# A change to a kernel

A Trainium2 kernel in raw Bass for eight cores. Each change is traced through the code before it is run; then its result is given, and at the end why.

## The inputs

From the reference program:

~~~python
kernel_name = 'mk_prb_d1_jaxref_1024_6a1c0f'
def setup_inputs(seed: int = 0):
    np.random.seed(seed)
    _w = jnp.asarray
    def _L0_attn_setup():
        import math
        import jax, jax.numpy as jnp
        import numpy as np
        H = 16
        def get_alibi_slopes(n):
            def pow2_slopes(n):
                start = 2 ** (-2 ** (-(math.log2(n) - 3)))
                return [start * start ** i for i in range(n)]
            if math.log2(n).is_integer():
                return pow2_slopes(n)
            c = 2 ** math.floor(math.log2(n))
            return pow2_slopes(c) + get_alibi_slopes(2 * c)[0::2][:n - c]
        def alibi_bias(num_heads, L, dtype=jnp.float32):
            slopes = jnp.asarray(get_alibi_slopes(num_heads), dtype=dtype)
            pos = jnp.arange(L)
            rel = (pos[None, :] - pos[:, None]).astype(dtype)
            bias = slopes[:, None, None] * rel[None, :, :]
            causal = pos[None, :] <= pos[:, None]
            return jnp.where(causal[None, :, :], bias, -jnp.inf)
        key = jax.random.key(seed)
        ks = jax.random.split(key, 4)
        D = 1024
        B, L = (2, 2048)
        s_in = 1.0 / math.sqrt(D)
        return {'x': jax.random.normal(ks[0], (B, L, D), dtype=jnp.float32), 'w_in': jax.random.normal(ks[1], (D, 3 * D), dtype=jnp.float32) * s_in, 'b_in': jnp.zeros((3 * D,), dtype=jnp.float32), 'w_out': jax.random.normal(ks[2], (D, D), dtype=jnp.float32) * s_in, 'b_out': jnp.zeros((D,), dtype=jnp.float32)}
    _L0_attn_in = _L0_attn_setup()
    def _L0_ffn_setup():
        import jax, jax.numpy as jnp
        import numpy as np
        HIDDEN = 1024
        INNER = 4096
        def _weight_quant(w):
            scale = 1.0 / jnp.clip(jnp.mean(jnp.abs(w)), 1e-05)
            wq = jnp.clip(jnp.round(w * scale), -1.0, 1.0) / scale
            return w + jax.lax.stop_gradient(wq - w)
        def _act_quant(x):
            scale = 127.0 / jnp.clip(jnp.max(jnp.abs(x), axis=-1, keepdims=True), 1e-05)
            xq = jnp.clip(jnp.round(x * scale), -128.0, 127.0) / scale
            return x + jax.lax.stop_gradient(xq - x)
        def _bitlinear(x, w):
            return jnp.einsum('bsi,oi->bso', _act_quant(x), _weight_quant(w))
        key = jax.random.key(seed)
        k0, k1, k2, k3 = jax.random.split(key, 4)
        x = jax.random.normal(k0, (4, 2048, HIDDEN), dtype=jnp.float32)
        w_gate = jax.random.normal(k1, (INNER, HIDDEN), dtype=jnp.float32) / np.sqrt(HIDDEN)
        w_up = jax.random.normal(k2, (INNER, HIDDEN), dtype=jnp.float32) / np.sqrt(HIDDEN)
        w_down = jax.random.normal(k3, (HIDDEN, INNER), dtype=jnp.float32) / np.sqrt(INNER)
        return {'x': x, 'w_gate': w_gate, 'w_up': w_up, 'w_down': w_down}
    _L0_ffn_in = _L0_ffn_setup()
    _d = {
        "L0_attn_x": _L0_attn_in["x"],
        "L0_attn_w_in": _L0_attn_in["w_in"],
        "L0_attn_b_in": _L0_attn_in["b_in"],
        "L0_attn_w_out": _L0_attn_in["w_out"],
        "L0_attn_b_out": _L0_attn_in["b_out"],
        "L0_ffn_w_gate": _L0_ffn_in["w_gate"],
        "L0_ffn_w_up": _L0_ffn_in["w_up"],
        "L0_ffn_w_down": _L0_ffn_in["w_down"],
    }
    _x0 = _d["L0_attn_x"]
    _d["L0_attn_x"] = jax.random.normal(jax.random.fold_in(jax.random.key(seed), 1), (8, 2048, 1024), dtype=_x0.dtype)
    del _x0
    return _d
~~~

## The kernel

This version passes the check below. Parts that the changes do not touch are left out, as marked.

~~~python
import contextlib
import numpy as np
import ml_dtypes
import concourse.bass as bass
import concourse.mybir as mybir
from concourse.bass_utils import run_bass_kernel_spmd
BFNP = ml_dtypes.bfloat16
F32 = mybir.dt.float32
BF16 = mybir.dt.bfloat16
F8 = mybir.dt.float8e4
I32 = mybir.dt.int32
AF = mybir.ActivationFunctionType
ALU = mybir.AluOpType
AX = mybir.AxisListType
L, D, H, DH, INNER = 2048, 1024, 16, 64, 4096
NT, ND, NO = L // 128, D // 128, INNER // 128
NB = 6
LAG = 12
MAGIC = float(np.float32(1.5 * 2 ** 23))
# ... lines 20 to 47 left out
        of = [st for st in steps if st["j"] == j]
# ... lines 49 to 69 left out
CHUNK_N = {chunk: n for n, chunk in enumerate(CHUNKS)}
# ... lines 71 to 79 left out
def attn_order():
# ... lines 81 to 111 left out
    for s in range(8):
        total, done, projs = len(keyss[(s, 0)]) + len(keyss[(s, 1)]), 0, 0
# ... lines 114 to 147 left out
def step_counts():
    at, n = {}, dict(score=0, exp=0, mask=0, pv=0)
    ring = [0, 0]
    for ev in ORDER:
# ... lines 152 to 161 left out
        elif ev[0] == "pv":
            n["pv"] += 1
            at[ev[1:]]["pv"] = n["pv"]
    return at
AT = step_counts()
def gate_codes_at():
    last = max(n for n, ev in enumerate(ORDER) if ev[0] == "proj")
    used = [CHUNK_N[ev] for ev in ORDER[:last] if ev[0] in ("abs", "code")]
    return max(used) + NB + 2
MG_AT = gate_codes_at()
def make_consts():
    kl = np.arange(128, dtype=np.float64)
    eb = np.zeros((128, N_EB), dtype=np.float32)
    for (h, delta), c in EB_COLS.items():
# ... lines 176 to 181 stand in the diff
        self.n = 0
    def inc(self, ins, by=1):
        ins.then_inc(self.sem, by)
        self.n += by
    def settled(self, e):
        e.wait_ge(self.sem, self.n)
class Kernel:
    def __init__(self):
# ... lines 190 to 192 left out
        self.x = d("x", [L, D], F32, kind="ExternalInput").ap()
        self.w_in = d("w_in", [D, 3 * D], F32, kind="ExternalInput").ap()
        self.b_in = d("b_in", [3 * D], F32, kind="ExternalInput").ap()
        self.w_out = d("w_out", [D, D], F32, kind="ExternalInput").ap()
        self.b_out = d("b_out", [D], F32, kind="ExternalInput").ap()
        self.w_gate = d("w_gate", [INNER, D], F32, kind="ExternalInput").ap()
        self.w_up = d("w_up", [INNER, D], F32, kind="ExternalInput").ap()
        self.w_down = d("w_down", [D, INNER], F32, kind="ExternalInput").ap()
        self.y = d("y", [L, D], F32, kind="ExternalOutput").ap()
# ... lines 202 to 210 stand in the diff
        self.c_m01 = nc.inline_tensor(m01_np, name="c_m01")
        self.c_id = nc.inline_tensor(id_np, name="c_id")
        self.wsrc = [self.w_gate.rearrange("(t p) f -> t p f", p=128),
                     self.w_up.rearrange("(t p) f -> t p f", p=128),
                     self.w_down.rearrange("(t p) (s f) -> s t p f", p=128, s=4)]
        self.wdst = [w.rearrange("(t p) f -> t p f", p=128) for w in (self.s_mg, self.s_mu, self.s_md)]
        self.memory()
        self.signals()
    def memory(self):
        nc = self.nc
        ar = nc.alloc_sbuf_tensor("ar", [128, 106416], BF16)
        def b(off, cols, parts=128):
            return ar[0:parts, off:off + cols]
# ... lines 224 to 229 left out
        self.dq1, self.dq2, self.dqg, self.dqu, self.ddq = (f(o + 32 * i, NT) for i in range(5))
        o += 160
        self.b_qk = f(o, 16)
        self.wsv = [f(o + 32 + 2 * i, 1) for i in range(3)]
# ... lines 234 to 240 left out
        self.rstd, self.shift, self.amax, self.qs, self.var = (f(o + 194 + 32 * i, NT) for i in range(5))
        self.nmv = [f(o + 386 + 2 * i, 1) for i in range(3)]
        o += 394
# ... lines 244 to 252 stand in the diff
        QK = WO + 8192
        WK = QK + 8192
        PB = WK + 4096
        OU = PB + 4096
        RB = OU + 8192
# ... lines 258 to 271 stand in the diff
        self.afm = [b(A + 2048 * c, 2048) for c in range(ND)]
        self.wo = b(WO, 8192)
        self.v_sb = b(V, NT * 1040)
# ... lines 275 to 277 left out
        self.p_sb = [[b(PB + 2048 * l + 512 * i, 512) for i in range(4)] for l in range(2)]
        self.o_un = [f(OU + 4096 * l, 2048, 65) for l in range(2)]
        self.rbc = [f(RB + 2048 * l, 1024, 64) for l in range(2)]
        self.oacc = [f(QK + 2048 * i, 1024) for i in range(4)]
        self.mg = b(X, 16384)
        self.mu = b(V, 16384)
        self.md = b(A, 16384)
        self.h2 = [f(WO, 4096), f(QK, 4096)]
# ... lines 286 to 292 stand in the diff
        self.P = [nc.alloc_psum_tensor(f"pb{i}", [128, 512], F32) for i in range(8)]
    def signals(self):
# ... lines 295 to 308 stand in the diff
            e.wait_ge(self.act["act_abs"], 32 * w + i + 1)
        else:
            e.wait_ge(self.dve["dve_code"], 32 * w + i + 1)
    def chunk_landed(self, e, n):
        e.wait_ge(self.d["d_w%d" % (n % NB)], 16 * (n // NB + 1))
    def sync(self, e):
        self.loaded = self.stored = 0
        xv = self.x.rearrange("(t p) d -> t p d", p=128)
        nv = self.s_n.rearrange("(t p) f -> t p f", p=128)
        for t in range(2):
            e.dma_start(out=self.xt[t], in_=xv[t]).then_inc(self.d["d_x%d" % t], 16)
        e.dma_start(out=self.ident, in_=self.c_id[:]).then_inc(self.d["d_id"], 16)
        for t in range(2, 4):
            e.dma_start(out=self.xt[t], in_=xv[t]).then_inc(self.d["d_x%d" % t], 16)
        e.dma_start(out=self.eb, in_=self.c_eb[:]).then_inc(self.d["d_const"], 16)
        e.dma_start(out=self.m01, in_=self.c_m01[:]).then_inc(self.d["d_const"], 16)
        for t in range(2, NT + 2):
            e.wait_ge(self.dve["dve_nb"], t - 1)
            if t < NT - 2:
                e.dma_start(out=self.xt[(t + 2) % 4], in_=xv[t + 2]).then_inc(self.d["d_x%d" % ((t + 2) % 4)], 16)
            e.dma_start(out=nv[t - 2], in_=self.nb[t % 2].bitcast(I32)).then_inc(self.d["d_n%d" % (t % 2)], 16)
            self.sp_loads(e, max(0, min(t - 8, NB)))
        for q in range(4):
            self.sp_loads(e, min(N_ATTN, MG_AT + 3 * q))
            if q == 0:
# ... lines 334 to 340 stand in the diff
        e.wait_ge(self.d["d_n1"], 16 * 8)
        for t in range(4):
            self.sp_nT(e, t)
        self.sp_codes_stored(e, 64)
        e.wait_ge(self.pe["pe_pv"], self.N_PV)
        e.wait_ge(self.d["d_rbc"], 32 * 16)
        for q in range(4):
            self.sp_wT(e, self.mu, self.s_mu, q, "d_muT")
        self.sp_loads(e, N_ATTN + NB)
        av = self.s_acc.rearrange("(t p) d -> t p d", p=128)
        for t in range(NT + LAG - 1):
            if t < 3:
                self.sp_loads(e, N_ATTN + 8 * (t + 2))
            elif t < 11:
                self.sp_loads(e, N_ATTN + 32 + 4 * (t - 2))
            if t + 4 < NT:
                self.sp_nT(e, t + 4)
            if t in (5, 7, 9, 11):
                k = (t - 5) // 2
# ... lines 360 to 380 stand in the diff
                        e.wait_ge(self.d["d_acc%d" % i], 16 * 4)
                else:
# ... lines 383 to 388 stand in the diff
                self.chunk_read(e, n - NB)
                kind, w, c = CHUNKS[n - NB]
                if kind == "code":
                    self.sp_codes(e, 32 * w + c + 1)
            _, w, c = CHUNKS[n]
            src = self.wsrc[w][c] if w < 2 else self.wsrc[w][c // 8, c % 8]
# ... lines 395 to 410 stand in the diff
        nv = self.s_n.rearrange("(t b i) (w q k) -> t q i w b k", b=4, i=32, q=4, k=32)
        for q in range(4):
# ... lines 413 to 420 stand in the diff
        for t in range(2):
            self.pe_xT(e, t)
        e.wait_ge(self.d["d_bias"], 32)
        for t in range(NT):
            if t + 2 < NT:
                self.pe_xT(e, t + 2)
            e.wait_ge(self.act["act_xT"], t + 1)
            for half in range(2):
                k = 2 * t + half
                if t == 0:
                    e.wait_ge(self.d["d_wv"], 16 * (half + 1))
                if k >= 4:
                    e.wait_ge(self.act["act_vout"], k - 3)
                for c in range(ND):
                    e.matmul(self.P[k % 4][:], self.xnfm[:, 2048 * c + 128 * t:2048 * c + 128 * t + 128],
# ... lines 436 to 442 left out
        e.wait_ge(self.act["act_vout"], 2 * NT)
        e.wait_ge(self.d["d_const"], 32)
        for ev in ORDER:
# ... lines 446 to 451 left out
            elif ev[0] == "mean":
# ... lines 453 to 455 left out
        for t in range(NT):
            if t % 8 == 0:
                e.wait_ge(self.dve["dve_norm"], 30 if t == 0 else 32)
            for half in range(2):
                k = 2 * t + half
                if t >= 2:
                    e.wait_ge((self.act["act_out"], self.dve["dve_out"])[half], t - 1)
                for c in range(ND):
                    e.matmul(self.P[2 + k % 4][:], self.afm[c][:, 128 * t:128 * t + 128],
                             self.wo[:, 1024 * c + 512 * half:1024 * c + 512 * half + 512],
# ... lines 466 to 476 stand in the diff
                for codes, sem, landed in ((mg, "pe_gate", ("d_mgT", 64)), (mu, "pe_up", ("d_muT", 64))):
                    if t == 0:
                        e.wait_ge(self.d[landed[0]], landed[1])
                    for oc in range(8):
# ... lines 481 to 488 stand in the diff
                            self.pe_sum(e, 2)
                        if t == 4 and sem == "pe_gate" and oc == 6:
                            self.pe_bcast(e, 2)
            s = t - LAG
            if s >= 0:
# ... lines 494 to 506 stand in the diff
        e.wait_ge(self.gp["gp_xb"], t + 1)
        if t >= 2:
            e.wait_ge(self.act["act_xT"], t - 1)
        bank = self.P[4 + t % 2][:].bitcast(BF16)
        for c in range(ND):
            ins = e.transpose(bank[:, 128 * c:128 * c + 128], self.xb[t % 2][:, 128 * c:128 * c + 128], self.ident)
        ins.then_inc(self.pe["pe_xT"], 1)
    def pe_ring(self, e, g):
        if g < 6:
            e.wait_ge(self.act["act_out"], NT)
            e.wait_ge(self.dve["dve_out"], NT)
            return
        t, i = divmod(g - 6, 16)
# ... lines 520 to 523 left out
    def pe_sum(self, e, w):
        e.wait_ge(self.dve["dve_wsum"], w + 1)
        e.matmul(self.P[6][0:1, 0:1], self.accs[:, 32:33], self.ones_col, start=True, stop=True).then_inc(self.pe["pe_wsum"], 1)
# ... lines 527 to 534 left out
    def pe_proj(self, e, hp, k, half):
# ... lines 536 to 546 left out
        for c in range(4 * half, 4 * half + 4):
            ins = e.matmul(self.P[proj_bank(hp, qk)][:], self.wqk[hp % 2][:, 1024 * qk + 128 * c:1024 * qk + 128 * c + 128],
                           self.xnfm[:, 2048 * c + 512 * tc:2048 * c + 512 * tc + 512],
                           start=(c == 0), stop=(c == ND - 1))
        if half == 1:
            ins.then_inc(self.pe["pe_qk"], 1)
    def pe_score(self, e, key):
        hp, qh, loc, j, ki = key
        st = PLAN[(head(hp, loc), qh)][(j, ki)]
        at = AT[key]
# ... lines 557 to 565 left out
    def pe_pv(self, e, key):
        hp, qh, loc, j, ki = key
        st = PLAN[(head(hp, loc), qh)][(j, ki)]
        at = AT[key]
        e.wait_ge(self.act["act_exp"], at["exp"])
        if at["mask"]:
            e.wait_ge(self.dve["dve_mask"], at["mask"])
# ... lines 573 to 579 left out
    def scalar(self, e):
        e.wait_ge(self.dve["dve_own"], 1)
        for i in range(NT + 4):
# ... lines 583 to 585 left out
            if 1 <= i <= NT:
# ... lines 587 to 589 left out
                e.activation(out=self.xt[t % 4], in_=self.xn[t % 2], func=AF.Identity,
                             scale=self.qs[:, t:t + 1], bias=self.magic).then_inc(self.act["act_y"], 1)
                e.wait_ge(self.pe["pe_xT"], t + 1)
                e.copy(out=self.xnfm.rearrange("p (c t) -> p c t", c=ND)[:, :, 128 * t:128 * t + 128],
                       in_=self.P[4 + t % 2][:].bitcast(BF16).rearrange("p (c t) -> p c t", c=ND)).then_inc(self.act["act_xT"], 1)
            if i >= 4:
                t = i - 4
                for half in range(2):
# ... lines 598 to 600 left out
                    e.copy(out=self.v_sb[:, o:o + 520].rearrange("p (h d) -> p h d", d=65)[:, :, 0:64],
                           in_=self.P[k % 4][:].rearrange("p (h d) -> p h d", d=64)).then_inc(self.act["act_vout"], 1)
            if i < NT:
                e.wait_ge(self.dve["dve_rstd"], i + 1)
                if i >= 2:
                    e.wait_ge(self.dve["dve_amax"], i - 1)
                    e.wait_ge(self.gp["gp_xb"], i - 1)
                    e.wait_ge(self.act["act_y"], i - 1)
# ... lines 609 to 619 left out
        for t in range(NT + 1):
            if t < NT:
# ... lines 622 to 624 left out
                e.copy(out=self.oacc[t % 4][:, 0:512], in_=self.P[2 + 2 * (t % 2)][:]).then_inc(self.act["act_out"], 1)
# ... lines 626 to 630 left out
        for t in range(NT):
# ... lines 632 to 636 left out
            for oc in range(8):
                e.wait_ge(self.pe["pe_gate"], 8 * t + oc + 1)
                e.activation(out=self.h2[t % 2][:, 512 * oc:512 * oc + 512], in_=self.P[(16 * t + oc) % 6][:], func=AF.Silu,
                             scale=self.dqg[:, t:t + 1]).then_inc(self.act["act_silu"], 1)
                if t < 4:
                    self.act_abs(e, 2, 8 * t + oc)
    def act_abs(self, e, w, r):
        n = CHUNK_N[("abs", w, r)]
        self.chunk_landed(e, n)
        if r == 0 and w > 0:
# ... lines 647 to 653 stand in the diff
        st = PLAN[(head(hp, loc), qh)][(j, ki)]
        at = AT[key]
        h = head(hp, loc)
        e.wait_ge(self.pe["pe_score"], at["score"])
        if self.pv_of_buffer[key]:
            e.wait_ge(self.pe["pe_pv"], self.pv_of_buffer[key])
        for q0, q1, delta in st["exps"]:
            col = EB_COLS[(h, delta)]
            ins = e.activation(out=self.p_sb[loc][at["ring"]][:, q0 - 512 * j:q1 - 512 * j],
                               in_=self.P[at["bank"]][0:128, q0 - st["wlo"]:q1 - st["wlo"]],
                               func=AF.Exp, bias=self.eb[:, col:col + 1])
        ins.then_inc(self.act["act_exp"], 1)
    def vector(self, e):
        own = self.own = Sig(self.dve["dve_own"])
        e.memset(self.magic, MAGIC)
# ... lines 669 to 672 left out
        own.inc(e.memset(self.ones_row, 1.0))
        for i in range(NT + 2):
            if i < NT:
                self.dve_stats(e, i)
            if 1 <= i <= NT:
                self.dve_amax(e, i - 1)
            if i < NT:
# ... lines 680 to 696 stand in the diff
                own.settled(e)
            if i >= 8 and i % 4 == 0:
                self.dve_qk(e, 0, i // 2 - 4)
# ... lines 700 to 702 left out
        for ev in ORDER:
            if ev[0] == "score":
                self.dve_mask(e, ev[1:])
            elif ev[0] == "proj":
                if ev[3] == 1:
                    self.dve_qk(e, ev[1], ev[2])
            elif ev[0] == "evac":
# ... lines 710 to 714 left out
                e.tensor_copy(out=self.o_un[loc][:, 512 * j:512 * j + 512],
                              in_=self.P[HBANK[self.chain[(hp, loc, j)] % 3]][0:65, :]).then_inc(self.dve["dve_evac"], 1)
# ... lines 717 to 725 left out
        for t in range(NT):
# ... lines 727 to 729 left out
            e.tensor_copy(out=self.oacc[t % 4][:, 512:1024], in_=self.P[3 + 2 * (t % 2)][:]).then_inc(self.dve["dve_out"], 1)
# ... lines 731 to 734 left out
        own.inc(e.tensor_scalar(out=self.dqg, in0=self.dq1, scalar1=self.mav[0], scalar2=1.0 / STEP, op0=ALU.mult, op1=ALU.mult))
        own.inc(e.tensor_scalar(out=self.dqu, in0=self.dq1, scalar1=self.mav[1], scalar2=1.0 / STEP, op0=ALU.mult, op1=ALU.mult))
# ... lines 737 to 751 left out
    def dve_nmul(self, e, i, loc):
        c0 = 1024 * (i % 2)
        e.wait_ge(self.d["d_rbc"], 32 * (i + 1))
        e.wait_ge(self.dve["dve_evac"], 4 * (i + 1))
        e.tensor_tensor(out=self.afm[SEQ[i // 2]][64 * loc:64 * loc + 64, c0:c0 + 1024], in0=self.o_un[loc][0:64, c0:c0 + 1024],
                        in1=self.rbc[loc], op=ALU.mult).then_inc(self.dve["dve_norm"], 1)
    def dve_stats(self, e, t):
        own = self.own
# ... lines 760 to 763 left out
        own.inc(e.bn_aggr(out=self.mv, in_=self.bst))
# ... lines 765 to 767 left out
    def dve_rstd(self, e, t):
        own, a, v = self.own, self.ln, self.var[:, t:t + 1]
        rs = self.rstd[:, t:t + 1]
        e.wait_ge(self.act["act_sqrt"], t + 1)
        own.inc(e.reciprocal(out=rs, in_=rs))
        own.settled(e)
        own.inc(e.scalar_tensor_tensor(out=a, in0=rs, scalar=v, in1=rs, op0=ALU.mult, op1=ALU.mult))
        own.settled(e)
        own.inc(e.tensor_scalar(out=a, in0=a, scalar1=-0.5, scalar2=1.5, op0=ALU.mult, op1=ALU.add))
        own.settled(e)
        own.inc(e.tensor_tensor(out=rs, in0=rs, in1=a, op=ALU.mult))
        own.settled(e)
        e.scalar_tensor_tensor(out=self.shift[:, t:t + 1], in0=self.mv[:, 0:1], scalar=-1.0, in1=rs,
                               op0=ALU.mult, op1=ALU.mult).then_inc(self.dve["dve_rstd"], 1)
    def dve_amax(self, e, t):
        own = self.own
        amax, qs = self.amax[:, t:t + 1], self.qs[:, t:t + 1]
        e.wait_ge(self.act["act_xn"], t + 1)
        e.reduce_max(out=amax, in_=self.xn[t % 2], axis=AX.X, apply_absolute_value=True).then_inc(self.dve["dve_amax"], 1)
        e.wait_ge(self.dve["dve_amax"], t + 1)
        own.inc(e.tensor_scalar_max(out=amax, in0=amax, scalar1=1e-5))
        own.settled(e)
        own.inc(e.tensor_scalar_mul(out=self.dq1[:, t:t + 1], in0=amax, scalar1=1.0 / 127.0))
        own.inc(e.reciprocal(out=qs, in_=amax))
        own.settled(e)
        e.tensor_scalar_mul(out=qs, in0=qs, scalar1=127.0).then_inc(self.dve["dve_qs"], 1)
    def dve_up(self, e, t):
        hs = self.h2[t % 2]
        for oc in range(8):
            e.wait_ge(self.pe["pe_up"], 8 * t + oc + 1)
            e.wait_ge(self.act["act_silu"], 8 * t + oc + 1)
            e.scalar_tensor_tensor(out=hs[:, 512 * oc:512 * oc + 512], in0=self.P[(16 * t + 8 + oc) % 6][:],
                                   scalar=self.dqu[:, t:t + 1], in1=hs[:, 512 * oc:512 * oc + 512],
                                   op0=ALU.mult, op1=ALU.mult).then_inc(self.dve["dve_h"], 1)
            if 4 <= t < 12 and oc % 2 == 1:
                self.dve_code(e, 2, 4 * (t - 4) + oc // 2)
    def dve_quant(self, e, t):
        own, hs = self.own, self.h2[t % 2]
        s = self.st[:, 2 + t % 2:3 + t % 2]
        e.wait_ge(self.dve["dve_h"], 8 * t + 8)
        own.inc(e.reduce_max(out=s, in_=hs, axis=AX.X, apply_absolute_value=True))
        own.settled(e)
        own.inc(e.tensor_scalar_max(out=s, in0=s, scalar1=1e-5))
        own.settled(e)
        own.inc(e.tensor_scalar_mul(out=self.dq2[:, t:t + 1], in0=s, scalar1=1.0 / 127.0))
        own.inc(e.reciprocal(out=s, in_=s))
        own.settled(e)
        own.inc(e.tensor_scalar_mul(out=s, in0=s, scalar1=127.0))
        own.settled(e)
        own.inc(e.tensor_scalar(out=hs, in0=hs, scalar1=s, scalar2=MAGIC, op0=ALU.mult, op1=ALU.add))
        own.settled(e)
        if t == 0:
            e.wait_ge(self.dve["dve_norm"], 32)
# ... lines 821 to 836 stand in the diff
        own.inc(e.tensor_tensor(out=self.acc[par], in0=self.acc[par], in1=self.xr[par], op=ALU.add))
        own.settled(e)
        if s >= 2:
# ... lines 840 to 847 stand in the diff
        e.wait_ge(self.act["act_abs"], 32 * (w + 1))
        e.reduce_sum(out=a[:, 32:33], in_=a[:, 0:32], axis=AX.X).then_inc(self.dve["dve_wsum"], 1)
    def dve_mean(self, e, w):
        own, a = self.own, self.accs
        e.wait_ge(self.pe["pe_wsum"], w + 1)
        own.inc(e.tensor_scalar_mul(out=a[0:1, 33:34], in0=self.P[6][0:1, 0:1], scalar1=1.0 / (4096.0 * 1024)))
        own.settled(e)
        own.inc(e.tensor_scalar_max(out=a[0:1, 33:34], in0=a[0:1, 33:34], scalar1=1e-5))
        own.settled(e)
        e.reciprocal(out=a[0:1, 34:35], in_=a[0:1, 33:34]).then_inc(self.dve["dve_wrec"], 1)
        e.wait_ge(self.pe["pe_wbc"], w + 1)
        own.inc(e.tensor_copy(out=self.mav[w], in_=self.P[6][0:128, 2:3]))
        own.inc(e.tensor_scalar_mul(out=self.nmv[w], in0=self.P[6][0:128, 2:3], scalar1=-1.0))
        e.tensor_scalar_mul(out=self.wsv[w], in0=self.P[6][0:128, 3:4], scalar1=STEP).then_inc(self.dve["dve_wsv"], 1)
        own.settled(e)
        e.wait_ge(self.dve["dve_wsv"], w + 1)
    def dve_code(self, e, w, c):
        own, n, done = self.own, CHUNK_N[("code", w, c)], 32 * w + c
        self.chunk_landed(e, n)
        if done:
            e.wait_ge(self.dve["dve_code"], done)
# ... lines 869 to 880 stand in the diff
        at = AT[key]
        if not at["mask"]:
            return
        pbuf = self.p_sb[loc][at["ring"]]
        e.wait_ge(self.act["act_exp"], at["exp"])
        m = st["mask"] - 512 * j
        e.tensor_tensor(out=pbuf[:, m:m + 128], in0=pbuf[:, m:m + 128], in1=self.m01,
                        op=ALU.mult).then_inc(self.dve["dve_mask"], 1)
    def dve_qk(self, e, hp, k):
        tc, qk = divmod(k, 2)
        par = hp % 2
        e.wait_ge(self.pe["pe_qk"], 8 * hp + k + 1)
        bank, bias = self.P[proj_bank(hp, qk)], self.b_qk[:, 8 * qk + SEQ[hp]:8 * qk + SEQ[hp] + 1]
        if qk == 0:
            e.tensor_scalar(out=self.q_fm[par][:, 512 * tc:512 * tc + 512], in0=bank[:], scalar1=self.qscale,
                            scalar2=bias, op0=ALU.mult, op1=ALU.add).then_inc(self.dve["dve_qk"], 1)
        else:
            e.tensor_scalar(out=self.k_fm[par][:, 512 * tc:512 * tc + 512], in0=bank[:], scalar1=bias,
                            scalar2=None, op0=ALU.add).then_inc(self.dve["dve_qk"], 1)
    def gpsimd(self, e):
        for half in range(2):
            e.dma_start(out=self.wv.rearrange("p (c f) -> p c f", c=ND)[:, :, 512 * half:512 * half + 512],
                        in_=self.w_in[:, 2 * D + 512 * half:2 * D + 512 * half + 512].rearrange("(c p) f -> p c f", p=128)).then_inc(self.d["d_wv"], 16)
        e.dma_start(out=self.bv_row, in_=self.b_in[2 * D:3 * D][None, :]).then_inc(self.d["d_bias"], 16)
        e.dma_start(out=self.bo_row, in_=self.b_out[None, :]).then_inc(self.d["d_bias"], 16)
# ... lines 906 to 917 stand in the diff
                    in_=self.w_out.rearrange("(c p) f -> p c f", p=128)).then_inc(self.d["d_wo"], 16)
        for ev in ORDER:
            if ev[0] == "load":
                self.gp_wqk(e, ev[1])
            elif ev[0] == "nsum":
# ... lines 923 to 927 left out
            elif ev[0] == "nrec":
                self.gp_nrec(e, ev[1])
            elif ev[0] == "nbc":
# ... lines 931 to 933 left out
        n2v = self.s_n2.rearrange("(t p) f -> t p f", p=128)
        yv = self.y.rearrange("(t p) d -> t p d", p=128)
        for t in range(NT + LAG):
            if t < NT:
                for hf in range(2):
                    e.wait_ge(self.dve["dve_n2b"], 2 * t + hf + 1)
                    e.dma_start(out=n2v[t, :, 1024 * hf:1024 * hf + 1024], in_=self.n2b[hf].bitcast(I32)).then_inc(self.d["d_n2s%d" % hf], 16)
            if t >= LAG:
                s = t - LAG
                e.wait_ge(self.dve["dve_y"], 2 * s + 2)
                e.dma_start(out=yv[s], in_=self.ys[s % 2]).then_inc(self.d["d_y%d" % (s % 2)], 16)
        e.wait_ge(self.d["d_y0"], 16 * 8)
        e.wait_ge(self.d["d_y1"], 16 * 8)
    def gp_nrec(self, e, i):
        e.wait_ge(self.dve["dve_recip"], i + 1)
        e.dma_start(out=self.s_rec[i].rearrange("l (p f) -> p l f", f=8),
                    in_=self.sums[i % 2].rearrange("p (l f) -> p l f", l=2)).then_inc(self.d["d_rec"], 16)
    def gp_nbc(self, e, i):
        e.wait_ge(self.d["d_rec"], 16 * (i + 1))
        if i > 0:
            e.wait_ge(self.dve["dve_norm"], 2 * i)
        for loc in range(2):
            e.dma_start(out=self.rbc[loc],
                        in_=self.s_rec[i, loc][None, :].broadcast_to([64, 1024])).then_inc(self.d["d_rbc"], 16)
    def gp_wqk(self, e, s):
        if s >= 2:
            e.wait_ge(self.pe["pe_qk"], 8 * (s - 1))
        for qk in range(2):
            c0 = D * qk + 128 * SEQ[s]
            e.dma_start(out=self.wqk[s % 2][:, 1024 * qk:1024 * qk + 1024].rearrange("p (c f) -> p c f", f=128),
                        in_=self.w_in[:, c0:c0 + 128].rearrange("(c p) f -> p c f", p=128)).then_inc(self.d["d_wqk%d" % (s % 2)], 16)
    def counts(self):
# ... lines 966 to 972 left out
        for ev in ORDER:
# ... lines 974 to 976 left out
            elif ev[0] == "score":
                key, at = ev[1:], AT[ev[1:]]
# ... lines 979 to 982 left out
            elif ev[0] == "pv":
                key, at = ev[1:], AT[ev[1:]]
# ... lines 985 to 1014 left out
def kernel(L0_attn_x, L0_attn_w_in, L0_attn_b_in, L0_attn_w_out, L0_attn_b_out,
# ... lines 1016 to 1021 left out
    w_gate = np.ascontiguousarray(np.asarray(L0_ffn_w_gate, dtype=np.float32))
    w_up = np.ascontiguousarray(np.asarray(L0_ffn_w_up, dtype=np.float32))
    w_down = np.ascontiguousarray(np.asarray(L0_ffn_w_down, dtype=np.float32))
    nc = program()
    in_maps = [dict(x=x[c], w_in=w_in, b_in=b_in, w_out=w_out, b_out=b_out,
                    w_gate=w_gate, w_up=w_up, w_down=w_down) for c in range(8)]
    res = run_bass_kernel_spmd(nc, in_maps, core_ids=list(range(8)))
    return np.stack([res.results[c]["y"] for c in range(8)], axis=0)
~~~

## The check

Each version is built for the chip and then run in the instruction-level simulator with its race detector on. The run must end, and the outputs must be finite and agree with the reference within bounds. A version can fail by a data race, a semaphore race, a deadlock, NaN or inf, wrong values, a read of memory that it has not written, or a refusal by the build. The simulator fills memory that was never written with NaN and refuses most reads of bytes that still belong to an earlier tile. The race detector takes semaphore waits and drains, with what follows from them, as order. Queue order serves between TensorE's matmuls and transposes, except in the row-tile case below; on another engine it does not order a compute instruction's write after an earlier compute instruction's read, whatever the distance. It also counts as data races, when nothing orders them, two engines on one PSUM bank and 32-partition quadrant, reads included; two matmuls from different row tiles of one tiling mode into one bank and quadrant; and two Pool instructions in which different Q7 cores both read or both write the same 16 partitions, the cores being counted from each operand's start partition. A wait on an engine's compute instruction covers its earlier compute instructions. Most reads of SBUF or PSUM bytes last written under another tensor's name are refused, padding included.

## Change 1, to the kernel above

~~~diff
--- before.py
+++ after.py
@@ -176,6 +176,8 @@
         eb[:, c] = (SLOPES[h] * (kl - delta - GWH[h] / 2)).astype(np.float32)
     m01 = (np.arange(128)[:, None] <= np.arange(128)[None, :]).astype(BFNP)
     return eb, m01, np.eye(128).astype(BFNP)
+def n2T_at(s):
+    return s % 2 if s < 6 else (s - 4) % 6
 class Sig:
     def __init__(self, sem):
         self.sem = sem
@@ -202,9 +204,9 @@
         self.s_n = d("s_n", [L, D // 2], I32).ap()
         self.s_rec = d("s_rec", [16, 2, 1024], F32).ap()
         self.s_acc = d("s_acc", [L, D], F32).ap()
-        self.s_mg = d("s_mg", [INNER, D // 4], I32).ap()
-        self.s_mu = d("s_mu", [INNER, D // 4], I32).ap()
-        self.s_md = d("s_md", [INNER, D // 4], I32).ap()
+        self.s_mg = d("s_mg", [INNER // 4, D * 2], BF16).ap()
+        self.s_mu = d("s_mu", [INNER // 4, D * 2], BF16).ap()
+        self.s_md = d("s_md", [INNER // 4, D * 2], BF16).ap()
         self.s_n2 = d("s_n2", [L, INNER // 2], I32).ap()
         eb_np, m01_np, id_np = make_consts()
         self.c_eb = nc.inline_tensor(eb_np, name="c_eb")
@@ -244,9 +246,8 @@
         self.ones_row128 = f(o, 128, 1)
         self.m01 = b(o + 256, 128)
         self.ones_row = b(o + 384, 128, 1)
-        self.bv_row = b(o + 512, 1024, 1)
-        self.bo_row = b(o + 1536, 1024, 1)
-        A = (o + 2560 + 15) // 16 * 16
+        self.bo_row = b(o + 512, 1024, 1)
+        A = (o + 1536 + 15) // 16 * 16
         X = A + 16384
         V = X + 16384
         WO = V + 16640
@@ -258,14 +259,14 @@
         WB = RB + 4096
         WS = WB + 2048 * NB
         self.wqb = [f(WB + 2048 * i, 1024) for i in range(NB)]
-        self.wqm = [b(WS + 512 * i, 512) for i in range(4)]
-        self.junk = b(WS + 2048, 1024)
-        self.cq = b(WS + 3072, 512)
+        self.wqm = [b(WS + 2048 * i, 2048) for i in range(2)]
+        self.cq = b(WS + 4096, 512)
+        self.bv_row = b(WS, 1024, 1)
         self.wv = b(A, 8192)
         self.xt = [f(A + 8192 + 2048 * i, 1024) for i in range(4)]
         self.xn = [f(OU + 2048 * i, 1024) for i in range(2)]
         self.ident = b(PB, 128)
-        self.nq = b(PB + 128, 1024)
+        self.nq = [b(PB + 128 + 1024 * i, 1024) for i in range(2)]
         self.xb = [b(RB + 1024 * i, 1024) for i in range(2)]
         self.nb = [b(RB + 2048 + 1024 * i, 1024) for i in range(2)]
         self.xnfm = b(X, 16384)
@@ -286,7 +287,7 @@
         self.nq2 = b(PB, 2048)
         self.n2b = [b(RB + 2048 * i, 2048) for i in range(2)]
         self.nT = [b(WK + 1024 * i, 1024) for i in range(4)]
-        self.n2T = [b(OU + 4096 * i, 4096) for i in range(2)]
+        self.n2T = [b(OU + 4096 * i, 4096) for i in range(2)] + [b(X + 4096 * i, 4096) for i in range(4)]
         self.acc = [f(WB + 2048 * i, 1024) for i in range(2)]
         self.xr = [f(WB + 8192 + 2048 * i, 1024) for i in range(2)]
         self.ys = [f(WB + 4096 + 2048 * i, 1024) for i in range(2)]
@@ -295,14 +296,14 @@
         def sems(names):
             return {n: self.stack.enter_context(self.nc.semaphore(n)) for n in names.split()}
         self.d = sems("d_const d_bqk d_bias d_wv d_wo d_wqk0 d_wqk1 d_x0 d_x1 d_x2 d_x3 d_id d_n0 d_n1 "
-                      "d_w0 d_w1 d_w2 d_w3 d_w4 d_w5 d_code0 d_code1 d_code2 d_code3 d_sums0 d_sums1 d_rec d_rbc d_mgT d_muT d_mdT "
-                      "d_acc0 d_acc1 d_acc2 d_acc3 d_nT0 d_nT1 d_nT2 d_nT3 d_n2s0 d_n2s1 d_n2T0 d_n2T1 "
+                      "d_w0 d_w1 d_w2 d_w3 d_w4 d_w5 d_code0 d_code1 d_sums0 d_sums1 d_rec d_rbc d_mgT d_muT d_mdT "
+                      "d_acc0 d_acc1 d_acc2 d_acc3 d_nT0 d_nT1 d_nT2 d_nT3 d_n2s0 d_n2s1 d_n2T0 d_n2T1 d_n2T2 d_n2T3 d_n2T4 d_n2T5 "
                       "d_res0 d_res1 d_y0 d_y1")
         self.pe = sems("pe_xT pe_v pe_qk pe_score pe_pv pe_wsum pe_wbc pe_out pe_gate pe_up pe_down")
         self.act = sems("act_sqrt act_xT act_xn act_y act_vout act_exp act_abs act_out act_silu")
         self.dve = sems("dve_own dve_var dve_rstd dve_amax dve_qs dve_nb dve_qk dve_mask dve_evac dve_recip dve_norm "
                         "dve_wsum dve_wrec dve_wsv dve_code dve_out dve_dq dve_h dve_n2b dve_y")
-        self.gp = sems("gp_xb")
+        self.gp = sems("gp_xb gp_nq")
     def chunk_read(self, e, n):
         kind, w, i = CHUNKS[n]
         if kind == "abs":
@@ -334,7 +335,7 @@
                 e.wait_ge(self.pe["pe_qk"], 64)
                 self.sp_codes_stored(e, 32)
             elif self.loaded == N_ATTN:
-                self.sp_codes(e, min(64, self.stored + 2))
+                self.sp_codes(e, min(64, self.stored + 4))
             self.sp_wT(e, self.mg, self.s_mg, q, "d_mgT")
         self.sp_loads(e, N_ATTN)
         e.wait_ge(self.d["d_n0"], 16 * 8)
@@ -360,21 +361,15 @@
                 if k == 0:
                     e.wait_ge(self.pe["pe_out"], 32)
                 self.sp_codes_stored(e, 64 + 8 * (k + 1))
-                mdv = self.s_md.rearrange("(s g i) (c q k) -> s q i c g k", s=4, i=32, q=4, k=32)
+                mdv = self.s_md.rearrange("(s g i) (c q r) -> s q i c g r", s=4, i=32, q=4, r=128)
                 for q in range(4):
-                    e.dma_start(out=self.md.bitcast(I32)[32 * q:32 * q + 32, 2048 * k:2048 * k + 2048].rearrange("i (c g k) -> i c g k", c=2, k=32),
+                    e.dma_start(out=self.md[32 * q:32 * q + 32, 4096 * k:4096 * k + 4096].rearrange("i (c g r) -> i c g r", c=4, r=128),
                                 in_=mdv[k, q]).then_inc(self.d["d_mdT"], 16)
             s = t - LAG + 1
             if s >= 0:
                 par = s % 2
-                e.wait_ge(self.d["d_n2s0"], 16 * (s + 1))
-                e.wait_ge(self.d["d_n2s1"], 16 * (s + 1))
-                if s >= 2:
-                    e.wait_ge(self.pe["pe_down"], 2 * (s - 1))
-                n2v = self.s_n2.rearrange("(t b i) (w q k) -> t q i w b k", b=4, i=32, q=4, k=32)
-                for q in range(4):
-                    e.dma_start(out=self.n2T[par].bitcast(I32)[32 * q:32 * q + 32, :].rearrange("i (w b k) -> i w b k", b=4, k=32),
-                                in_=n2v[s, q]).then_inc(self.d["d_n2T%d" % par], 16)
+                if s < 6:
+                    self.sp_n2T(e, s)
                 if s < 2:
                     e.wait_ge(self.dve["dve_code"], 96)
                     for i in range(4):
@@ -383,6 +378,11 @@
                     e.wait_ge(self.dve["dve_y"], 2 * (s - 1))
                 e.dma_start(out=self.acc[par], in_=av[s]).then_inc(self.d["d_res%d" % par], 16)
                 e.dma_start(out=self.xr[par], in_=xv[s]).then_inc(self.d["d_res%d" % par], 16)
+                if s == 5:
+                    for ahead in (6, 7, 8):
+                        self.sp_n2T(e, ahead)
+                elif s > 5 and s + 3 < NT:
+                    self.sp_n2T(e, s + 3)
     def sp_loads(self, e, upto):
         for n in range(self.loaded, upto):
             if n >= NB:
@@ -395,16 +395,29 @@
             e.dma_start(out=self.wqb[n % NB], in_=src).then_inc(self.d["d_w%d" % (n % NB)], 16)
         self.loaded = upto
     def sp_codes(self, e, upto):
-        for done in range(self.stored, upto):
-            w, c = divmod(done, 32)
-            e.wait_ge(self.dve["dve_code"], done + 1)
-            e.dma_start(out=self.wdst[w][c],
-                        in_=self.wqm[done % 4].bitcast(I32)).then_inc(self.d["d_code%d" % (done % 4)], 16)
-        self.stored = max(self.stored, upto)
+        for g in range(self.stored // 4, upto // 4):
+            w, c = divmod(g, 8)
+            e.wait_ge(self.dve["dve_code"], 4 * g + 4)
+            e.dma_start(out=self.wdst[w][c], in_=self.wqm[g % 2]).then_inc(self.d["d_code%d" % (g % 2)], 16)
+        self.stored = max(self.stored, upto // 4 * 4)
     def sp_codes_stored(self, e, n):
         self.sp_codes(e, n)
-        for i in range(4):
-            e.wait_ge(self.d["d_code%d" % i], 4 * n)
+        for i in range(2):
+            e.wait_ge(self.d["d_code%d" % i], 2 * n)
+    def sp_n2T(self, e, s):
+        at = n2T_at(s)
+        e.wait_ge(self.d["d_n2s0"], 16 * (s + 1))
+        e.wait_ge(self.d["d_n2s1"], 16 * (s + 1))
+        if 2 <= s < 6:
+            e.wait_ge(self.pe["pe_down"], 2 * (s - 1))
+        elif 6 <= s < 10:
+            e.wait_ge(self.pe["pe_gate"], 8 * NT)
+        elif s >= 10:
+            e.wait_ge(self.pe["pe_down"], 2 * (s - 5))
+        n2v = self.s_n2.rearrange("(t b i) (w q k) -> t q i w b k", b=4, i=32, q=4, k=32)
+        for q in range(4):
+            e.dma_start(out=self.n2T[at].bitcast(I32)[32 * q:32 * q + 32, :].rearrange("i (w b k) -> i w b k", b=4, k=32),
+                        in_=n2v[s, q]).then_inc(self.d["d_n2T%d" % at], 16)
     def sp_nT(self, e, t):
         if t >= 4:
             e.wait_ge(self.pe["pe_up"], 8 * (t - 3))
@@ -413,8 +426,8 @@
             e.dma_start(out=self.nT[t % 4].bitcast(I32)[32 * q:32 * q + 32, :].rearrange("i (w b k) -> i w b k", b=4, k=32),
                         in_=nv[t, q]).then_inc(self.d["d_nT%d" % (t % 4)], 16)
     def sp_wT(self, e, codes, stored, q, sem):
-        e.dma_start(out=codes.bitcast(I32)[32 * q:32 * q + 32, :].rearrange("i (c g k) -> i c g k", c=2, k=32),
-                    in_=stored.rearrange("(g i) (c q k) -> q i c g k", i=32, q=4, k=32)[q]).then_inc(self.d[sem], 16)
+        e.dma_start(out=codes[32 * q:32 * q + 32, :].rearrange("i (c g r) -> i c g r", c=4, r=128),
+                    in_=stored.rearrange("(g i) (c q r) -> q i c g r", i=32, q=4, r=128)[q]).then_inc(self.d[sem], 16)
     def tensor(self, e):
         e.wait_ge(self.d["d_id"], 16)
         e.wait_ge(self.dve["dve_own"], 1)
@@ -466,11 +479,11 @@
                              start=(c == 0), stop=False)
                 e.matmul(self.P[2 + k % 4][:], self.ones_row, self.bo_row[0:1, 512 * half:512 * half + 512],
                          start=False, stop=True).then_inc(self.pe["pe_out"], 1)
-        mg = self.mg.bitcast(F8).rearrange("p (c t o) -> p c o t", c=2, o=4)
-        mu = self.mu.bitcast(F8).rearrange("p (c t o) -> p c o t", c=2, o=4)
-        md = self.md.bitcast(F8).rearrange("p (c t o) -> p c o t", c=8, o=4)
-        nT = [tile.rearrange("p (c h t l) -> p c h l t", c=2, h=2, l=2) for tile in self.nT]
-        n2T = [tile.rearrange("p (c h t l) -> p c h l t", c=8, h=2, l=2) for tile in self.n2T]
+        mg = self.mg.bitcast(F8).rearrange("p (c t o) -> p c o t", c=4, o=2)
+        mu = self.mu.bitcast(F8).rearrange("p (c t o) -> p c o t", c=4, o=2)
+        md = self.md.bitcast(F8).rearrange("p (c t o) -> p c o t", c=16, o=2)
+        nT = [tile.rearrange("p (c t o) -> p c o t", c=4, o=2) for tile in self.nT]
+        n2T = [tile.rearrange("p (c t o) -> p c o t", c=16, o=2) for tile in self.n2T]
         for t in range(NT + LAG):
             if t < NT:
                 e.wait_ge(self.d["d_nT%d" % (t % 4)], 64 * (t // 4 + 1))
@@ -481,8 +494,8 @@
                         g = 16 * t + oc + (0 if sem == "pe_gate" else 8)
                         self.pe_ring(e, g)
                         for c in range(ND):
-                            ins = e.matmul(self.P[g % 6][:], nT[t % 4][:, c // 4, c % 4 // 2, c % 2],
-                                           codes[:, c // 4, c % 4, 512 * oc:512 * oc + 512],
+                            ins = e.matmul(self.P[g % 6][:], nT[t % 4][:, c // 2, c % 2],
+                                           codes[:, c // 2, c % 2, 512 * oc:512 * oc + 512],
                                            start=(c == 0), stop=(c == ND - 1))
                         ins.then_inc(self.pe[sem], 1)
                         if t == 4 and sem == "pe_gate" and oc == 0:
@@ -494,13 +507,13 @@
                 if s == 0:
                     e.wait_ge(self.d["d_mdT"], 256)
                     e.wait_ge(self.dve["dve_wsv"], 3)
-                e.wait_ge(self.d["d_n2T%d" % (s % 2)], 64 * (s // 2 + 1))
+                e.wait_ge(self.d["d_n2T%d" % n2T_at(s)], 64 * sum(n2T_at(i) == n2T_at(s) for i in range(s + 1)))
                 for half in range(2):
                     if s >= 1:
                         e.wait_ge(self.dve["dve_y"], 2 * s - 1 + half)
                     for c in range(NO):
-                        ins = e.matmul(self.P[6 + half][:], n2T[s % 2][:, c // 4, c % 4 // 2, c % 2],
-                                       md[:, c // 4, c % 4, 512 * half:512 * half + 512],
+                        ins = e.matmul(self.P[6 + half][:], n2T[n2T_at(s)][:, c // 2, c % 2],
+                                       md[:, c // 2, c % 2, 512 * half:512 * half + 512],
                                        start=(c == 0), stop=(c == NO - 1))
                     ins.then_inc(self.pe["pe_down"], 1)
     def pe_xT(self, e, t):
@@ -647,7 +660,7 @@
             e.wait_ge(self.dve["dve_wsum"], w)
         if w + r > 0:
             e.wait_ge(self.act["act_abs"], 32 * w + r)
-        e.activation(out=self.junk, in_=self.wqb[n % NB], func=AF.Abs,
+        e.activation(out=self.wqb[n % NB], in_=self.wqb[n % NB], func=AF.Abs,
                      accum_out=self.accs[:, r:r + 1]).then_inc(self.act["act_abs"], 1)
     def act_exp(self, e, key):
         hp, qh, loc, j, ki = key
@@ -680,17 +693,10 @@
                 self.dve_rstd(e, i)
             if i >= 2:
                 t = i - 2
-                e.wait_ge(self.act["act_y"], t + 1)
-                if t >= 1:
-                    e.wait_ge(self.dve["dve_nb"], t)
-                for h in range(2):
-                    own.inc(e.tensor_scalar(out=self.nq.rearrange("t (c h p l) -> t h c p l", c=2, h=2, l=2)[:, h],
-                                            in0=self.xt[t % 4].rearrange("t (c p h l) -> t h c p l", c=2, h=2, l=2)[:, h],
-                                            scalar1=MAGIC, scalar2=None, op0=ALU.subtract))
-                own.settled(e)
+                e.wait_ge(self.gp["gp_nq"], t + 1)
                 if t >= 2:
                     e.wait_ge(self.d["d_n%d" % (t % 2)], 16 * (t // 2))
-                e.transpose(out=self.nb[t % 2].bitcast(I32), in_=self.nq.bitcast(I32)).then_inc(self.dve["dve_nb"], 1)
+                e.transpose(out=self.nb[t % 2].bitcast(I32), in_=self.nq[t % 2].bitcast(I32)).then_inc(self.dve["dve_nb"], 1)
             if i == 5:
                 e.wait_ge(self.d["d_bqk"], 32)
                 own.inc(e.tensor_scalar_mul(out=self.b_qk[:, 0:8], in0=self.b_qk[:, 0:8], scalar1=0.125))
@@ -821,16 +827,16 @@
         for hf in range(2):
             if t + hf >= 1:
                 e.wait_ge(self.dve["dve_n2b"], 2 * t + hf)
-            for h in range(2):
-                own.inc(e.tensor_scalar(out=self.nq2.rearrange("t (c h p l) -> t h c p l", c=4, h=2, l=2)[:, h],
-                                        in0=hs[:, 2048 * hf:2048 * hf + 2048].rearrange("t (c p h l) -> t h c p l", c=4, h=2, l=2)[:, h],
-                                        scalar1=MAGIC, scalar2=None, op0=ALU.subtract))
+            own.inc(e.tensor_scalar(out=self.nq2, in0=hs[:, 2048 * hf:2048 * hf + 2048], scalar1=MAGIC, scalar2=None,
+                                    op0=ALU.subtract))
             own.settled(e)
             if t >= 1:
                 e.wait_ge(self.d["d_n2s%d" % hf], 16 * t)
             e.transpose(out=self.n2b[hf].bitcast(I32), in_=self.nq2.bitcast(I32)).then_inc(self.dve["dve_n2b"], 1)
     def dve_y(self, e, s):
         own, par = self.own, s % 2
+        def rows(tile):
+            return tile.rearrange("p (m b k) -> p m b k", m=4, b=4)
         own.inc(e.tensor_scalar(out=self.ddq[:, s:s + 1], in0=self.dq2[:, s:s + 1], scalar1=self.mav[2], scalar2=1.0 / STEP, op0=ALU.mult, op1=ALU.mult))
         own.settled(e)
         e.wait_ge(self.d["d_res%d" % par], 32 * (s // 2 + 1))
@@ -840,8 +846,8 @@
             e.wait_ge(self.d["d_y%d" % par], 16 * (s // 2))
         for half in range(2):
             e.wait_ge(self.pe["pe_down"], 2 * s + half + 1)
-            e.scalar_tensor_tensor(out=self.ys[par][:, 512 * half:512 * half + 512], in0=self.P[6 + half][:],
-                                   scalar=self.ddq[:, s:s + 1], in1=self.acc[par][:, 512 * half:512 * half + 512],
+            e.scalar_tensor_tensor(out=rows(self.ys[par][:, 512 * half:512 * half + 512]), in0=self.P[6 + half][:].rearrange("p (b m k) -> p m b k", b=4, m=4),
+                                   scalar=self.ddq[:, s:s + 1], in1=rows(self.acc[par][:, 512 * half:512 * half + 512]),
                                    op0=ALU.mult, op1=ALU.add).then_inc(self.dve["dve_y"], 1)
     def dve_sum(self, e, w):
         a = self.accs
@@ -869,12 +875,20 @@
         chunk = self.wqb[n % NB]
         own.inc(e.tensor_scalar(out=chunk, in0=chunk, scalar1=self.mav[w], scalar2=self.nmv[w], op0=ALU.min, op1=ALU.max))
         own.settled(e)
-        own.inc(e.tensor_scalar(out=self.cq.bitcast(F8), in0=chunk, scalar1=self.wsv[w], scalar2=None,
-                                op0=ALU.mult, saturate=False))
-        own.settled(e)
-        if done >= 4:
-            e.wait_ge(self.d["d_code%d" % (done % 4)], 16 * (done // 4))
-        e.transpose(out=self.wqm[done % 4].bitcast(I32), in_=self.cq.bitcast(I32)).then_inc(self.dve["dve_code"], 1)
+        cq = self.cq.bitcast(F8)
+        if w < 2:
+            own.inc(e.tensor_scalar(out=cq, in0=chunk, scalar1=self.wsv[w], scalar2=None, op0=ALU.mult, saturate=False))
+        else:
+            for g in range(2):
+                own.inc(e.tensor_scalar(out=cq[:, 512 * g:512 * g + 512].rearrange("p (b m k) -> p b m k", b=4, m=4),
+                                        in0=chunk[:, 512 * g:512 * g + 512].rearrange("p (m b k) -> p b m k", m=4, b=4),
+                                        scalar1=self.wsv[w], scalar2=None, op0=ALU.mult, saturate=False))
+        own.settled(e)
+        g, m = divmod(done, 4)
+        if g >= 2:
+            e.wait_ge(self.d["d_code%d" % (g % 2)], 16 * (g // 2))
+        e.transpose(out=self.wqm[g % 2].rearrange("p (j m k) -> p m j k", m=4, k=32)[:, m],
+                    in_=self.cq.rearrange("p (j k) -> p j k", k=32)).then_inc(self.dve["dve_code"], 1)
     def dve_mask(self, e, key):
         hp, qh, loc, j, ki = key
         st = PLAN[(head(hp, loc), qh)][(j, ki)]
@@ -906,12 +920,19 @@
         for qk in range(2):
             e.dma_start(out=self.b_qk[:, 8 * qk:8 * qk + 8], in_=self.b_in[D * qk:D * qk + D].rearrange("(j p) -> p j", p=128),
                         allow_slow_non_contiguous=True).then_inc(self.d["d_bqk"], 16)
-        for i in range(NT):
+        for i in range(NT + 2):
             if i < NT:
                 e.wait_ge(self.act["act_xn"], i + 1)
                 if i >= 2:
                     e.wait_ge(self.pe["pe_xT"], i - 1)
                 e.tensor_copy(out=self.xb[i % 2], in_=self.xn[i % 2]).then_inc(self.gp["gp_xb"], 1)
+            if i >= 2:
+                t = i - 2
+                e.wait_ge(self.act["act_y"], t + 1)
+                if t >= 2:
+                    e.wait_ge(self.dve["dve_nb"], t - 1)
+                e.tensor_scalar(out=self.nq[t % 2], in0=self.xt[t % 4], scalar1=MAGIC, scalar2=None,
+                                op0=ALU.subtract).then_inc(self.gp["gp_nq"], 1)
             if i in (0, 8):
                 self.gp_wqk(e, i // 8)
         e.dma_start(out=self.wo.rearrange("p (c f) -> p c f", c=ND),
~~~

### Trace

**Step 1. The hunks.**
1. `n2T_at(s)`: a new slot index.
2. `s_mg/s_mu/s_md` become BF16 `[1024, 2048]`.
3. `bv_row` leaves the constants, so A drops by 1024 columns.
4. `wqm` becomes two tiles of 2048. `junk` goes, `bv_row` sits at WS, and `nq` becomes two tiles.
5. `n2T` becomes six tiles, four of them at X.
6. Semaphores: two `d_code`, six `d_n2T`, a new `gp_nq`.
7. SP: `sp_codes` stores groups of four, `sp_n2T` runs ahead, and `mdv` and `sp_wT` get new views.
8. PE: new views of `mg`, `mu`, `md`, `nT`, `n2T`.
9. ACT: `act_abs` writes in place.
10. DVE: `nq` subtraction removed, `nq2` linear, `dve_y` and `dve_code` re-viewed, 2-byte transposes.
11. Pool: the `nq` subtraction is added and the loop has two more trips.

**Step 2. Space.** WS held 2048 + 1024 + 512 = 3584 columns and now holds 4096 + 512 = 4608, which is +1024. A falls by exactly 1024, because 2560 − 1536 is a multiple of 16. The end of `ar` is unchanged.

**Step 3. `bv_row` under `wqm[0]`.** Could a code overwrite the bias row before the V matmuls read it? `dve_code` comes after `dve_mean`, which waits on `pe_wbc`. PE issues that in ORDER, after `e.wait_ge(self.act["act_vout"], 2 * NT)`. The reads are done by then.

**Step 4. Pool's `nq`.** For t=0 Pool waits `act_y` 1 and writes `nq[0]`; DVE waits `gp_nq` 1 and transposes. For t=2 Pool waits `dve_nb` 1, so the transpose of tile 0 has read `nq[0]`. For t=15 it waits `dve_nb` 14, which covers tile 13, the previous user of `nq[1]`.

SP reloads `xt[(t+2)%4]` after `dve_nb` ≥ t−1. That transpose waited on `gp_nq`, so Pool's read of the slot is behind it. Operands are SBUF only, as Pool needs, and all partitions start at 0.

Is there a cycle? Pool trip i needs `act_xn` i+1, which needs `dve_rstd` i+1. DVE issues that in trip i before waiting for `gp_nq` i−1. `act_y` i−1 belongs to ACT trip i−1. No cycle appears.

`nq[1]` reaches PB+2176, into `p_sb[1][0]`. The first exp waits on a score whose `dve_qk` wait is among lines 557-565, left out. The old `nq` had the same last reader, tile 15's transpose, under `p_sb[0]`.

**Step 5. `act_abs` in place.** The next load of the slot goes through `chunk_read`, which waits `act_abs` 32w+i+1. The codes read their own reloaded chunks. Closed.

**Step 6. Groups of codes.** `dve_code` at done=8 is g=2, m=0 and waits `d_code0` 16, the store of group 0. At done=12 it waits `d_code1` 16. `sp_codes_stored(32)` waits 64 on each semaphore, four stores of 16. For the stores to happen, SP must reach `sp_codes(4)`, which comes when the chunk six after code 3 is loaded; code 3 needs nothing from group 2. No hang is seen.

**Step 7. `n2T` slots.** s=6..9 use slots 2..5 in X, over `mg`, after `pe_gate` 128. s=10 uses slot 0, last read by s=4, and waits `pe_down` 10, which is s=4's second half. s=12 uses slot 2, last read by s=6, and waits 14. PE's wait for s=10 counts uses 0, 2, 4, 10: 256 = four groups of 64. SP at s=5 has already issued the residual loads through s=5, so PE can reach the last gate matmul. Order and counts hold.

**Step 8. Activation layout.** `nq` is linear, so int32 pair P holds features 2P and 2P+1. After the 32x32 transpose and `sp_nT`, partition p, block w holds pair 128w+p for every token. The PE view `"p (c t o) -> p c o t"` gives feature 256c+2p+o. This is consistent.

**Step 9. Gate and up weight layout.** For chunk 4c+m, `cq` pair 32j+i of row 32a+k goes to `wqm` row 32a+i, column 128j+32m+k. That column comes from `"p (j m k) -> p m j k"` at `[:, m]`. The Trainium skill describes VectorE's transpose as independent 32x32 blocks, which agrees. The strided output is not otherwise covered there.

The store puts this at `s_mg[128c+32a+i, 128j+32m+k]`. `sp_wT` takes row 32g+i with g=4c+a, and column 128(4c'+q)+r with r=32m+k. Partition 32q+i then holds pair 128c'+p, which matches step 8 on the contraction side.

On the free side the position is 128g+r = 512c+128a+32m+k. The row of `w_gate` there is 512c+128m+32a+k. So inside each 512 the axes a and m are swapped. Position 32 (a=0, m=1) holds inner unit 128.

Gate and up share this order, so `h2` is finite and paired correctly, but it stands in swapped order. `dve_quant` keeps that order through `nq2`, `n2b` and `n2T`, where position 256c+2p+o is contracted.

**Step 10. Does the down weight undo the swap?** The question is whether `dve_code` with w=2 reorders the columns of `w_down`. The output is `cq[...].rearrange("p (b m k) -> p b m k", b=4, m=4)` and the input is `chunk[...].rearrange("p (m b k) -> p m b k", m=4, b=4)`.

Each is a plain split with its axes left in stored order; only the letters differ. Output index (x, y, k) is address 128x+32y+k, and so is input index (x, y, k). Element 32 goes to element 32 and element 128 to 128. The copy is the identity.

So `md` at contraction position 32 holds the column of inner unit 32, while `n2T` there holds inner unit 128. Only positions with a=m agree, 4 of 16 blocks. The down product is wrong for every token.

**Step 11. The output side.** `mdv` gives output position 128g+r by the same rule, so PSUM column 128a+32m+k is model column 128m+32a+k within each half. `dve_y` uses `rows` = `"p (m b k) -> p m b k"` for `ys` and `acc`, and `"p (b m k) -> p b m k"` for PSUM. These again are plain splits with equal shapes [128, 4, 4, 32], so the build accepts them and nothing is reordered. The FFN result is also added to the wrong columns of `acc`.

**Step 12. Could something cancel it?** The scales `dqg`, `dqu`, `ddq` and `wsv` are per token or per tensor, and the row maximum ignores order. `yv[s]` stores `ys` linearly. Nothing later permutes columns.

**Step 13. Weighing.** No race, hang or refusal was found in the printed lines. The swap left by the transposed layout is certain on every schedule, and it scrambles most of the FFN contribution with finite numbers. The forecast is that the run ends with finite outputs that disagree with the reference.

Verdict before the run: it gives wrong values (chance of passing: 4 in 100).

### Result

The version was refused by the build.

~~~text
AssertionError: scalar_tensor_tensor: in0 lowers to [[512, 128], [32, 4], [128, 4], [1, 32]], which has 3 free dimensions of more than one element; the compiler back end takes at most two besides the partition dimension (contiguous dimensions merge: slice or rearrange the operand so that they do, or issue one scalar_tensor_tensor per outer index) (the compiler back end: "ScalarTensorTensor instruction requires 2D or 3D inputs")
  line 1034, in program: BUILT["nc"] = Kernel().build()
  line 1027, in build: block.vector(self.vector)
  line 754, in vector: self.dve_y(e, t - LAG)
  line 849, in dve_y: e.scalar_tensor_tensor(out=rows(self.ys[par][:, 512 * half:512 * half + 512]), in0=self.P[6 + half][:].rearrange("p (b m k) -> p m b k", b=4, m=4),
~~~

## Trying a fix

The message refuses `in0` of the `scalar_tensor_tensor` in `dve_y`. Its view of `P[6 + half]`, `"p (b m k) -> p m b k"`, takes m first: stride 32, count 4, then b: stride 128, count 4, then k: stride 1, count 32. A step of 128 inside a step of 32 merges with neither neighbour, so three free dimensions remain where two are allowed. The views made by `rows` are plain splits and merge. Change 1 put this reorder in to undo the m/b swap of the stored down weight, so Step 11 misread it as plain. One instruction per m keeps the reorder with two free dimensions, and the weight layout stays. `dve_y` must still gain one count per half. The other printed `scalar_tensor_tensor` operands are contiguous.

~~~diff
--- before.py
+++ after.py
@@ -847,7 +847,11 @@
         for half in range(2):
             e.wait_ge(self.pe["pe_down"], 2 * s + half + 1)
-            e.scalar_tensor_tensor(out=rows(self.ys[par][:, 512 * half:512 * half + 512]), in0=self.P[6 + half][:].rearrange("p (b m k) -> p m b k", b=4, m=4),
-                                   scalar=self.ddq[:, s:s + 1], in1=rows(self.acc[par][:, 512 * half:512 * half + 512]),
-                                   op0=ALU.mult, op1=ALU.add).then_inc(self.dve["dve_y"], 1)
+            for m in range(4):
+                ins = e.scalar_tensor_tensor(out=rows(self.ys[par][:, 512 * half:512 * half + 512])[:, m],
+                                             in0=self.P[6 + half][:].rearrange("p (b m k) -> p m b k", b=4, m=4)[:, m],
+                                             scalar=self.ddq[:, s:s + 1],
+                                             in1=rows(self.acc[par][:, 512 * half:512 * half + 512])[:, m],
+                                             op0=ALU.mult, op1=ALU.add)
+            ins.then_inc(self.dve["dve_y"], 1)
     def dve_sum(self, e, w):
         a = self.accs
~~~

With m fixed, `in0` is four runs of 32 at stride 128, two free dimensions; `out` and `in1` are 128 contiguous columns of equal shape. The four pieces write disjoint columns, and only the last increments `dve_y`, which covers the earlier ones, so totals stay at two per tile. PSUM position 128b+32m+k lands in model column 128m+32b+k. The remaining risk is a later refusal or a race that the build stop hid, especially in the new `nq` or `n2T` slots. Chance of passing: 77 in 100.

The patched version passed the check.

The patched version passed, so the build takes the four calls per half, and the values agree: the column reorder in `dve_y` does restore model order, and the one in `dve_code` matches the swapped hidden units. It was not run on a chip. The patch cures the fault and keeps every part of change 1, at the price of eight instructions per tile where two stood. The run does not test the `nq` or `n2T` slots alone.

## Why change 1 failed

Dimensions merge only where the outer step equals the inner step times the inner count, and what is left is what the build counts. The limit for `scalar_tensor_tensor` comes from the message. Before the change all three tensor operands in `dve_y` were runs of 512 contiguous columns, one free dimension each. The `tensor_scalar` in `dve_code` carries the same kind of reorder, and the build took it.

On a chip. The build refuses this version, so no program exists and nothing reaches a chip.

On a chip. The build refuses this version, so no program exists and nothing reaches a chip.

The trace in hindsight. Step 11 went wrong: it read the PSUM view as a plain split and took equal shapes as enough for the build to accept it. Writing out the steps of the view and trying to merge them would have shown both the reorder and the dimension count.

Step 10 misreads `dve_code` in the same way. Address 128b+32m+k of `cq` receives column 128m+32b+k, which is the swap that step 9 derived for the hidden units. `dve_y` likewise returns PSUM column 128b+32m+k to model column 128m+32b+k. The wrong values forecast in steps 10 to 13 therefore do not follow from the code. The patched version keeps both reorders, and its outputs agree with the reference.

To carry over. When a change gives a `scalar_tensor_tensor` operand a new view, by `rearrange` or by a slice, write out each dimension's step and count, merge what is contiguous, and count what remains: the build takes at most two free dimensions of more than one element besides the partition.
